# A change to a kernel

A Trainium2 kernel in Tile for eight cores. Each change is traced through the code before it is run; then its result is given, and at the end why.

## The kernel

This version passes the check below.

~~~python
from concourse import bass, mybir
from concourse.libnrt import PhysicalAddress, get_dma_mask_from_physical, logical_to_physical_core_id
from concourse.kernels.custom_comms.operand import DstId, remote_transfer
from concourse.masks import make_identity
F32 = mybir.dt.float32
BF = mybir.dt.bfloat16
ALU = mybir.AluOpType
AF = mybir.ActivationFunctionType
NT = 6272
WR = 896
def input_shard_spec():
    return {"x": (("core_a", "core_b"), None, "hbm", None)}
def chip_phys(arm):
    lg0 = arm.logical - arm.logical % 8
    return [logical_to_physical_core_id(lg, arm.node_id_4 & 1, trn_type="TRN2") for lg in range(lg0, lg0 + 8)]
def kernel(tc, ins, outs):
    nc = tc.nc
    x, out = ins["x"], outs[0]
    lpc = nc.allow_low_precision(reason="bf16 storage, fp32 accumulation")
    lpc.__enter__()
    V, A, P_, T = nc.vector, nc.scalar, nc.gpsimd, nc.tensor
    def mm(o, l, r, start=True, stop=True, tp=None):
        if tp is None:
            T.matmul(o, l, r, start=start, stop=stop)
        else:
            T.matmul(o, l, r, start=start, stop=stop, tile_position=tp)
    def exchange(dst, src):
        with tc.collective(replica_groups=[list(range(8))], shared_outs=[dst], sems=1) as cc:
            (recv,) = cc.sems
            inc = cc.remote_dma_broadcast_einops(dst, src, remote_sem=recv, repeat="R p f -> S p R f")
            cc.wait_inc(recv, inc, acquire=[dst])
    pid = V.partition_id()
    half = pid % 2
    pbase = (pid // 2) * 2
    itop = nc.s_assert_within(8 + half * (pid - 9), 0, 8)
    ibot = nc.s_assert_within(pid + 1 + half * (7 - pid), 0, 8)
    with tc.sbuf_pool(name="const", bufs=1) as cp:
        rows = cp.tile([32, 128], BF, name="rows")
        x1 = cp.tile([128, NT], BF, name="x1")
        t1 = cp.tile([128, NT], BF, name="t1")
        wq = cp.tile([128, 3, 128], BF, name="wq")
        wo = cp.tile([128, 128], BF, name="wo")
        W1 = cp.tile([128, 384], BF, name="W1")
        Wf1 = cp.tile([128, 1024], BF, name="Wf1")
        Wf2 = cp.tile([128, 8, 128], BF, name="Wf2")
        WP = cp.tile([128, 4, 128], BF, name="WP")
        dwb = cp.tile([128, 32, 9], BF, name="dwb")
        al = cp.tile([128, 2], BF, name="al")
        brow = cp.tile([128, 256], BF, name="brow")
        ident = cp.tile([128, 128], BF, name="ident")
        ones = cp.tile([128, 128], BF, name="ones")
        onesm = cp.tile([128, 1], BF, name="onesm")
        bones = cp.tile([128, 128], F32, name="bones")
        m01 = cp.tile([128, 2], F32, name="m01")
        ind = cp.tile([128, 2], BF, name="ind")
        mask16 = cp.tile([128, 32], F32, name="mask16")
        sm = cp.tile([128, 32], F32, name="sm")
        epsc = cp.tile([128, 1], F32, name="epsc")
        negC = cp.tile([128, 1], F32, name="negC")
        WqT = cp.tile([128, 384], BF, name="WqT")
        Wc = cp.tile([128, 384], BF, name="Wc")
        woT = cp.tile([128, 128], BF, name="woT")
        svec = cp.tile([128, 16], F32, name="svec")
        smb = cp.tile([128, 8], BF, name="smb")
        st1 = cp.tile([128, 2], F32, name="st1")
        e1 = cp.tile([128, 8, 2], F32, name="e1")
        st2 = cp.tile([128, 2], F32, name="st2")
        e2 = cp.tile([128, 8, 2], F32, name="e2")
        bst = cp.tile([128, 14, 6], F32, name="bst")
        bst2 = cp.tile([128, 14, 6], F32, name="bst2")
        vecs = [("L0_conv_ln_gamma", 1), ("L0_conv_ln_beta", 1), ("L0_conv_b_qkv", 3), ("L0_conv_b_out", 1),
                ("L1_conv_bqkv", 3), ("L1_conv_dw_b", 1), ("L1_conv_bproj", 1), ("L1_conv_bn1_g", 1),
                ("L1_conv_bn1_b", 1), ("L1_conv_bn1_m", 1), ("L1_conv_bn1_v", 1), ("L1_conv_bfc1", 8),
                ("L1_conv_bfc2", 1), ("L1_conv_bn2_g", 1), ("L1_conv_bn2_b", 1), ("L1_conv_bn2_m", 1),
                ("L1_conv_bn2_v", 1)]
        col = {}
        off = 0
        V.memset(rows[:], 0.0)
        for n, k in vecs:
            col[n] = off
            off += k
        def C(n, k=0):
            n = ("L0_conv_" if n in ("ln_gamma", "ln_beta", "b_qkv", "b_out") else "L1_conv_") + n
            return sm[:, col[n] + k:col[n] + k + 1]
        with tc.sbuf_pool(name="l0", bufs=1) as lp, tc.psum_pool(name="ps0", bufs=1) as pp:
            xs = lp.tile([128, NT], BF, name="xs")
            xf = x.rearrange("b c h w -> (b c) (h w)")
            A.dma_start(out=wq[:], in_=ins["L0_conv_w_qkv"].rearrange("(j p) c -> p j c", p=128))
            for k in range(7):
                nc.sync.dma_start(out=xs[:, k * WR:(k + 1) * WR], in_=xf[:, k * WR:(k + 1) * WR])
            for i, (n, k) in enumerate(vecs):
                (P_ if i < 6 else nc.sync).dma_start(out=rows[col[n]:col[n] + k, :], in_=ins[n].rearrange("(k p) -> k p", k=k))
            P_.dma_start(out=wo[:], in_=ins["L0_conv_w_out"][:, :])
            nc.sync.dma_start(out=W1[:], in_=ins["L1_conv_Wqkv"][:, :])
            nc.sync.dma_start(out=al[:, 0:1], in_=ins["L1_conv_alpha1"].rearrange("(o a) -> o a", o=1).to_broadcast([128, 1]))
            nc.sync.dma_start(out=al[:, 1:2], in_=ins["L1_conv_alpha2"].rearrange("(o a) -> o a", o=1).to_broadcast([128, 1]))
            nc.sync.dma_start(out=Wf1[:], in_=ins["L1_conv_Wfc1"][:, :])
            nc.sync.dma_start(out=Wf2[:], in_=ins["L1_conv_Wfc2"].rearrange("(m p) o -> p m o", p=128))
            for s in range(4):
                nc.sync.dma_start(out=WP[32 * s:32 * s + 32], in_=ins["L1_conv_Wproj"].rearrange("(i e) o -> e i o", e=32))
                nc.sync.dma_start(out=dwb[32 * s:32 * s + 32].rearrange("p e t -> p (e t)"),
                                  in_=ins["L1_conv_dw_w"][32 * s:32 * s + 32].rearrange("e o a b -> o (e a b)").to_broadcast([32, 288]))
            P_.memset(brow[:], 0.0)
            P_.dma_start(out=brow[0:1, :], in_=ins["L1_conv_bqkv"].rearrange("(o n) -> o n", o=1)[:, 128:384])
            make_identity(nc, ident[:])
            V.memset(ones[:], 1.0)
            V.memset(onesm[:], 1.0 / 128)
            V.memset(epsc[:], 1e-5)
            V.memset(negC[:], 0.0)
            V.memset(ind[:], 0.0)
            V.memset(ind[0:64, 0:1], 1.0)
            V.memset(ind[64:128, 1:2], 1.0)
            idf = lp.tile([128, 128], F32, name="idf")
            V.tensor_copy(idf[:], ident[:])
            b4 = lp.tile([128, 32], F32, name="b4")
            V.reduce_sum(b4[:], idf[:].rearrange("p (g k) -> p g k", k=4), axis=mybir.AxisListType.X)
            V.tensor_scalar(b4[:], b4[:], 0.125, None, op0=ALU.mult)
            V.tensor_copy(bones[:].rearrange("p (g k) -> p g k", k=4), b4[:].rearrange("p (g o) -> p g o", o=1).to_broadcast([128, 32, 4]))
            b16 = lp.tile([128, 8], F32, name="b16")
            V.reduce_sum(b16[:], idf[:].rearrange("p (g k) -> p g k", k=16), axis=mybir.AxisListType.X)
            V.reduce_sum(m01[:], b16[:].rearrange("p (j t) -> p t j", t=2), axis=mybir.AxisListType.X)
            V.tensor_scalar(mask16[:].rearrange("p (t k) -> p t k", t=2), m01[:].rearrange("p (t o) -> p t o", o=1).to_broadcast([128, 2, 16]), 0.25, None, op0=ALU.mult)
            def pa(nm="a"):
                return pp.tile([128, 512], F32, name=nm, tag="a", bufs=4)
            ND = 9
            asum = lp.tile([128, 2, 14 - ND], F32, name="asum")
            junk = lp.tile([128, 448], BF, name="junk")
            for i in range(ND):
                V.bn_stats(bst[:, i, :], xs[:, 448 * i:448 * i + 448])
            ps = pa()
            mm(ps[:, 0:32], rows[0:32, :], ident[0:32, 0:32])
            A.activation(sm[:], ps[:, 0:32], AF.Copy)
            ps = pa()
            for j in range(3):
                mm(ps[:, 128 * j:128 * j + 128], wq[:, j, :], ident[:])
            A.activation(WqT[:], ps[:, 0:384], AF.Copy)
            Wg = lp.tile([128, 384], F32, name="Wg")
            A.activation(Wg[:], ps[:, 0:384], AF.Copy, scale=C("ln_gamma"))
            cent = lp.tile([128, 128], F32, name="cent")
            P_.tensor_scalar(cent[:], idf[:], -1.0 / 128, None, op0=ALU.add)
            ps = pa()
            mm(ps[:, 0:384], cent[:], Wg[:])
            A.activation(Wc[:, 0:128], ps[:, 0:128], AF.Copy, scale=0.25)
            A.activation(Wc[:, 128:256], ps[:, 128:256], AF.Copy)
            WvP = lp.tile([128, 2, 4, 16], BF, name="WvP")
            A.activation(WvP[:].rearrange("c p j d -> c j p d"), ps[:, 256:384].rearrange("c (j p d) -> c j p d", j=4, p=2), AF.Copy)
            P_.tensor_copy(smb[:, 0:1], C("ln_beta"))
            ps = pa()
            mm(ps[:, 0:1], WqT[:, 0:128], smb[:, 0:1])
            mm(ps[:, 1:2], WqT[:, 256:384], smb[:, 0:1])
            mm(ps[:, 128:256], wo[:], ident[:])
            A.activation(woT[:], ps[:, 128:256], AF.Copy)
            bq = svec[:, 0:1]
            V.tensor_scalar(bq, ps[:, 0:1], C("b_qkv", 0), 0.25, op0=ALU.add, op1=ALU.mult)
            V.tensor_scalar(smb[:, 1:2], ps[:, 1:2], C("b_qkv", 2), None, op0=ALU.add)
            ps = pa()
            mm(ps[:, 0:1], woT[:], smb[:, 1:2])
            bo = svec[:, 1:2]
            V.tensor_scalar(bo, ps[:, 0:1], C("b_out"), None, op0=ALU.add)
            def gn_scale(e, s_ap, nb_ap, tag):
                w = lp.tile([128, 8], F32, name="gnw" + tag)
                V.tensor_tensor(w[:, 0:2], e[:, bass.ds(pbase, 1), :].rearrange("p a f -> p (a f)"),
                                e[:, bass.ds(pbase + 1, 1), :].rearrange("p a f -> p (a f)"), op=ALU.add)
                p = pa()
                mm(p[:, 0:2], bones[:], w[:, 0:2])
                V.tensor_copy(w[:, 2:4], p[:, 0:2])
                V.scalar_tensor_tensor(w[:, 4:5], w[:, 2:3], w[:, 2:3], w[:, 3:4], op0=ALU.mult, op1=ALU.subtract)
                V.tensor_scalar(w[:, 4:5], w[:, 4:5], -1.0, 0.0, op0=ALU.mult, op1=ALU.max)
                A.activation(w[:, 5:6], w[:, 4:5], AF.Ln, bias=epsc[:])
                A.activation(s_ap, w[:, 5:6], AF.Exp, scale=-0.5)
                V.scalar_tensor_tensor(nb_ap, w[:, 2:3], -1.0, s_ap, op0=ALU.mult, op1=ALU.mult)
            def stats_out(bs, st, tag):
                mv = lp.tile([128, 2], F32, name="mv" + tag)
                V.bn_aggr(mv[:], bs[:])
                V.tensor_copy(st[:, 0:1], mv[:, 0:1])
                V.scalar_tensor_tensor(st[:, 1:2], mv[:, 0:1], mv[:, 0:1], mv[:, 1:2], op0=ALU.mult, op1=ALU.add)
            for i in range(14 - ND):
                sl = slice(448 * (ND + i), 448 * (ND + i) + 448)
                A.activation(junk[:], xs[:, sl], AF.Identity, accum_out=asum[:, 0, i:i + 1])
                A.activation(junk[:], xs[:, sl], AF.Square, accum_out=asum[:, 1, i:i + 1])
            mv1 = lp.tile([128, 6], F32, name="mv1")
            V.bn_aggr(mv1[:, 0:2], bst[:, 0:ND, :])
            V.scalar_tensor_tensor(mv1[:, 1:2], mv1[:, 0:1], mv1[:, 0:1], mv1[:, 1:2], op0=ALU.mult, op1=ALU.add)
            V.tensor_scalar(mv1[:, 2:4], mv1[:, 0:2], ND / 14.0, None, op0=ALU.mult)
            V.reduce_sum(mv1[:, 4:6], asum[:], axis=mybir.AxisListType.X)
            V.scalar_tensor_tensor(st1[:], mv1[:, 4:6], 1.0 / NT, mv1[:, 2:4], op0=ALU.mult, op1=ALU.add)
            exchange(e1[:], st1[:])
            s1, o1 = svec[:, 2:3], svec[:, 3:4]
            gn_scale(e1, s1, o1, "1")
            NV = 2
            Vb = [lp.tile([128, 14, 4, 32], BF, name=f"Vb{i}") for i in range(NV)]
            for i in range(NV):
                P_.memset(Vb[i][:], 0.0)
            st = [dict() for _ in range(7)]
            GR = [(0, 8), (8, 6)]
            def tl(k, nm, shape, bufs, dt=BF):
                st[k][nm] = lp.tile(shape, dt, name=nm, tag=nm, bufs=bufs)
                return st[k][nm]
            def A1(k):
                g = tl(k, "g", [128, WR], 3)
                sq = tl(k, "sq", [128, WR], 2)
                V.tensor_scalar(g[:], xs[:, k * WR:(k + 1) * WR], s1, o1, op0=ALU.mult, op1=ALU.add)
                (V if k == 0 else P_).tensor_tensor(sq[:], g[:], g[:], op=ALU.mult)
            def A2(k):
                g, sq = st[k]["g"], st[k]["sq"]
                ps = pa()
                for c in range(7):
                    mm(ps[:, c:c + 1], g[:, 128 * c:128 * c + 128], onesm[:])
                for c in range(7):
                    mm(ps[:, 8 + c:9 + c], sq[:, 128 * c:128 * c + 128], onesm[:])
                ln = tl(k, "ln", [128, 3, 8], 2, F32)
                rs = tl(k, "rs", [128, 8], 2)
                V.tensor_copy(ln[:, 0, 0:7], ps[:, 0:7])
                V.tensor_tensor(ln[:, 1, 0:7], ln[:, 0, 0:7], ln[:, 0, 0:7], op=ALU.mult)
                V.tensor_tensor(ln[:, 1, 0:7], ps[:, 8:15], ln[:, 1, 0:7], op=ALU.subtract)
                V.tensor_scalar(ln[:, 1, 0:7], ln[:, 1, 0:7], 0.0, None, op0=ALU.max)
                A.activation(ln[:, 2, 0:7], ln[:, 1, 0:7], AF.Ln, bias=epsc[:])
                A.activation(rs[:, 0:7], ln[:, 2, 0:7], AF.Exp, scale=-0.5)
            def spread(ps, lo, col):
                t = lo
                while t < lo + 448:
                    c = t // 128
                    e = min(lo + 448, 128 * c + 128)
                    mm(ps[:, t - lo:e - lo], col(c), ident[:, t - 128 * c:e - 128 * c])
                    t = e
            def A3(k):
                g, rs = st[k]["g"], st[k]["rs"]
                xn = tl(k, "xn", [128, WR], 2)
                xnv = xn[:].rearrange("p (w r c) -> p r w c", r=8, c=8)
                for hh in range(2):
                    ps = pa()
                    lo = 448 * hh
                    spread(ps, lo, lambda c: rs[:, c:c + 1].to_broadcast([128, 128]))
                    V.tensor_tensor(xnv[:, 4 * hh:4 * hh + 4], g[:, lo:lo + 448].rearrange("p (r w c) -> p r w c", r=4, c=8),
                                    ps[:, 0:448].rearrange("p (r w c) -> p r w c", r=4, c=8), op=ALU.mult)
            def QK(k, hh):
                w0, nw = GR[hh]
                lo, n = 64 * w0, 64 * nw
                xn = st[k]["xn"]
                if hh == 0:
                    tl(k, "Q", [128, WR], 2)
                    tl(k, "Km", [128, 14, 2, 64], 2)
                Q, Km = st[k]["Q"], st[k]["Km"]
                ps = pa()
                mm(ps[:, 0:n], Wc[:, 128:256], xn[:, lo:lo + n])
                ks = lp.tile([128, 512], BF, name="ks", tag="ks", bufs=2)
                A.activation(ks[:, 0:n], ps[:, 0:n], AF.Copy)
                kv = ks[:, 0:n].rearrange("p (w t) -> p w t", t=64)
                P_.tensor_scalar(Km[:, w0:w0 + nw, 0, :], kv, m01[:, 0:1], None, op0=ALU.mult)
                V.tensor_scalar(Km[:, w0:w0 + nw, 1, :], kv, m01[:, 1:2], None, op0=ALU.mult)
                ps = pa()
                mm(ps[:, 0:n], Wc[:, 0:128], xn[:, lo:lo + n])
                A.activation(Q[:, lo:lo + n], ps[:, 0:n], AF.Identity, bias=bq)
            def VV(k, hh):
                w0, nw = GR[hh]
                lo, n = 64 * w0, 64 * nw
                xn = st[k]["xn"]
                vb = Vb[k % NV]
                ps = pa()
                for w in range(nw):
                    for p in range(2):
                        mm(ps[64 * p:64 * p + 64, 64 * w:64 * w + 64], xn[:, lo + 64 * w:lo + 64 * w + 64],
                           WvP[:, p].rearrange("c j d -> c (j d)"), tp=(0, 64 * p))
                vc = lp.tile([128, 512], BF, name="vc", tag="vc", bufs=2)
                V.tensor_copy(vc[:, 0:n], ps[:, 0:n])
                vcv = vc[:, 0:n].rearrange("p (w j d) -> p w j d", j=4, d=16)
                P_.tensor_copy(vb[0:64, w0:w0 + nw, :, 0:16], vcv[0:64])
                P_.tensor_copy(vb[64:128, w0:w0 + nw, :, 16:32], vcv[64:128])
            def SE(k, hh, jj):
                w0, nw = GR[hh]
                n = 64 * nw
                Q, Km = st[k]["Q"], st[k]["Km"]
                if jj == 0:
                    st[k]["P%d" % hh] = lp.tile([128, 4, n], BF, name="P%d" % hh, tag="P%d" % hh, bufs=2)
                Ph = st[k]["P%d" % hh]
                sp = pp.tile([128, 2, 512], F32, name="s", tag="s", bufs=2)
                for w in range(nw):
                    for j2 in range(2):
                        j = 2 * jj + j2
                        mm(sp[:, j2, 64 * w:64 * w + 64], Km[32 * j:32 * j + 32, w0 + w].rearrange("p a t -> p (a t)"),
                           Q[32 * j:32 * j + 32, 64 * (w0 + w):64 * (w0 + w) + 64], tp=(32 * j, 0))
                A.activation(Ph[:, 2 * jj:2 * jj + 2, :], sp[:, :, 0:n], AF.Exp, bias=negC[:])
            def PV(k, hh):
                w0, nw = GR[hh]
                lo, n = 64 * w0, 64 * nw
                Ph, vb = st[k]["P%d" % hh], Vb[k % NV]
                if hh == 0:
                    tl(k, "osb", [128, WR], 2)
                po = pa()
                for w in range(nw):
                    for j in range(4):
                        mm(po[32 * j:32 * j + 32, 64 * w:64 * w + 64], vb[:, w0 + w, j, :], Ph[:, j, 64 * w:64 * w + 64], tp=(0, 32 * j))
                A.activation(st[k]["osb"][:, lo:lo + n], po[:, 0:n], AF.Copy)
            def ZZ(k):
                zp = pa()
                for hh in range(2):
                    w0, nw = GR[hh]
                    Ph = st[k]["P%d" % hh]
                    for pr in range(nw // 2):
                        for j in range(4):
                            c = 8 * (w0 // 2 + pr) + 2 * j
                            mm(zp[:, c:c + 2], Ph[:, j, 128 * pr:128 * pr + 128], ind[:])
                rz = tl(k, "rz", [128, 56], 2)
                V.reciprocal(rz[:], zp[:, 0:56])
                rzx = tl(k, "rzx", [128, 7, 128], 2)
                P_.tensor_copy(rzx[:].rearrange("p a (h d) -> p (a h) d", d=16), rz[:].rearrange("p (h o) -> p h o", o=1).to_broadcast([128, 56, 16]))
            def NO(k):
                rzx, o_sb = st[k]["rzx"], st[k]["osb"]
                on = tl(k, "on", [128, WR], 2)
                for hh in range(2):
                    lo = 448 * hh
                    ps = pa()
                    spread(ps, lo, lambda c: rzx[:, c, :])
                    V.tensor_tensor(on[:, lo:lo + 448], o_sb[:, lo:lo + 448], ps[:, 0:448], op=ALU.mult)
            def PR(k):
                onv = st[k]["on"][:].rearrange("p (w r c) -> p r w c", r=8, c=8)
                for hh in range(2):
                    lo = k * WR + 448 * hh
                    ps = pa()
                    mm(ps[:, 0:448], woT[:], onv[:, 4 * hh:4 * hh + 4])
                    V.scalar_tensor_tensor(x1[:, lo:lo + 448], ps[:, 0:448], bo, xs[:, lo:lo + 448], op0=ALU.add, op1=ALU.add)
                    V.bn_stats(bst2[:, 2 * k + hh, :], x1[:, lo:lo + 448])
            def do(f, k, *a):
                if 0 <= k < 7:
                    f(k, *a)
            for t in range(-3, 8):
                do(SE, t, 0, 0)
                do(SE, t, 0, 1)
                do(PV, t - 1, 1)
                do(ZZ, t - 1)
                do(QK, t + 1, 0)
                do(A2, t + 2)
                do(SE, t, 1, 0)
                do(VV, t + 1, 0)
                do(NO, t - 1)
                do(SE, t, 1, 1)
                do(PV, t, 0)
                do(QK, t + 1, 1)
                do(VV, t + 1, 1)
                do(A3, t + 2)
                do(PR, t - 1)
                do(A1, t + 3)
            stats_out(bst2, st2, "2")
            exchange(e2[:], st2[:])
            s2, o2 = svec[:, 4:5], svec[:, 5:6]
            gn_scale(e2, s2, o2, "2")
        l1ctx = tc.sbuf_pool(name="l1", bufs=1)
        lp = l1ctx.__enter__()
        with tc.psum_pool(name="ps1", bufs=1) as pp:
            W1s = lp.tile([128, 384], BF, name="W1s")
            BR = lp.tile([128, 256], BF, name="BR")
            V.tensor_scalar(W1s[:], W1[:], s2, None, op0=ALU.mult)
            V.scalar_tensor_tensor(BR[:], W1[:, 128:384], o2, brow[:], op0=ALU.mult, op1=ALU.add)
            V.tensor_copy(smb[:, 2:3], o2)
            cs = lp.tile([128, 8], F32, name="cs")
            a1, a2, x1a, x1b, c2 = (svec[:, 6:7], svec[:, 7:8], svec[:, 8:9], svec[:, 9:10], svec[:, 10:11])
            bq1 = svec[:, 11:12]
            wpr = lp.tile([128, 128], BF, name="wpr")
            nc.sync.dma_start(out=wpr[:], in_=ins["L1_conv_Wproj"][:, :])
            alf = lp.tile([128, 2], F32, name="alf")
            V.tensor_copy(alf[:], al[:])
            for n, (bn, a_) in enumerate((("bn1", a1), ("bn2", a2))):
                A.activation(cs[:, 0:1], C(bn + "_v"), AF.Ln, bias=epsc[:])
                A.activation(cs[:, 1:2], cs[:, 0:1], AF.Exp, scale=-0.5)
                V.tensor_tensor(cs[:, 2:3], cs[:, 1:2], C(bn + "_g"), op=ALU.mult)
                V.tensor_tensor(a_, cs[:, 2:3], alf[:, n:n + 1], op=ALU.add)
                V.tensor_tensor(cs[:, 3:4], cs[:, 2:3], C(bn + "_m"), op=ALU.mult)
                V.tensor_tensor(cs[:, 4 + n:5 + n], C(bn + "_b"), cs[:, 3:4], op=ALU.subtract)
            V.scalar_tensor_tensor(c2, C("bfc2"), a2, cs[:, 5:6], op0=ALU.mult, op1=ALU.add)
            V.tensor_copy(smb[:, 3:4], C("dw_b"))
            ps = pp.tile([128, 512], F32, name="k", tag="k", bufs=1)
            mm(ps[:, 0:1], W1[:, 0:128], smb[:, 2:3])
            mm(ps[:, 1:2], wpr[:], smb[:, 3:4])
            V.tensor_tensor(bq1, ps[:, 0:1], C("bqkv", 0), op=ALU.add)
            V.tensor_tensor(cs[:, 6:7], ps[:, 1:2], C("bproj"), op=ALU.add)
            V.tensor_tensor(cs[:, 6:7], cs[:, 6:7], o2, op=ALU.add)
            V.scalar_tensor_tensor(x1b, cs[:, 6:7], a1, cs[:, 4:5], op0=ALU.mult, op1=ALU.add)
            V.tensor_tensor(x1a, a1, s2, op=ALU.mult)
            qp = lp.tile([128, 58, 114], BF, name="qp")
            P_.memset(qp[:, :, 0:1], 0.0)
            P_.memset(qp[:, :, 113:114], 0.0)
            pay = lp.tile([128, 256], BF, name="pay")
            e3 = lp.tile([128, 9, 256], BF, name="e3")
            P_.memset(e3[:, 8, :], 0.0)
            pctx = pp.tile([128, 128], F32, name="ctx", tag="ctx", bufs=1)
            def qproj(t):
                ps = pp.tile([128, 512], F32, name="q", tag="q", bufs=2)
                mm(ps[:, 0:448], W1s[:, 0:128], x1[:, 448 * t:448 * t + 448])
                A.activation(qp[:, 1 + 4 * t:5 + 4 * t, 1:113], ps[:, 0:448].rearrange("p (r c) -> p r c", c=112), AF.Relu, bias=bq1)
            qproj(0)
            qproj(13)
            P_.tensor_copy(pay[:, 32:144], qp[:, 1, 1:113])
            P_.tensor_copy(pay[:, 144:256], qp[:, 56, 1:113])
            for gidx in range(13):
                cks = list(range(4 * gidx, min(49, 4 * gidx + 4)))
                n = len(cks)
                ps = pp.tile([128, 4, 256], F32, name="kv", tag="kv", bufs=2)
                for i, c in enumerate(cks):
                    mm(ps[:, i, :], x1[:, 128 * c:128 * c + 128], W1s[:, 128:384], stop=False)
                    mm(ps[:, i, :], ones[:], BR[:], start=False)
                kk = lp.tile([128, 4, 128], BF, name="kk", tag="kk", bufs=3)
                vv = lp.tile([128, 4, 128], BF, name="vv", tag="vv", bufs=3)
                A.activation(kk[:, 0:n, :], ps[:, 0:n, 0:128], AF.Relu)
                V.tensor_copy(vv[:, 0:n, :], ps[:, 0:n, 128:256])
                for i, c in enumerate(cks):
                    mm(pctx[:], kk[:, i, :], vv[:, i, :], start=(c == 0), stop=(c == 48))
            for i in range(4):
                sl = slice(32 * i, 32 * i + 32)
                V.tensor_tensor(pay[sl, 0:32], pctx[sl, sl], mask16[sl, :], op=ALU.mult)
            exchange(e3[:, 0:8, :], pay[:])
            for t in range(1, 13):
                qproj(t)
            V.tensor_copy(qp[:, 0, 1:113], e3[:, bass.ds(itop, 1), 144:256].rearrange("p a n -> p (a n)"))
            V.tensor_copy(qp[:, 57, 1:113], e3[:, bass.ds(ibot, 1), 32:144].rearrange("p a n -> p (a n)"))
            cx = lp.tile([128, 32], F32, name="cx")
            V.tensor_tensor(cx[:], e3[:, bass.ds(pbase, 1), 0:32].rearrange("p a n -> p (a n)"),
                            e3[:, bass.ds(pbase + 1, 1), 0:32].rearrange("p a n -> p (a n)"), op=ALU.add)
            Wt = lp.tile([128, 9, 32], BF, name="Wt")
            V.tensor_tensor(Wt[:], dwb[:].rearrange("p e t -> p t e"), cx[:].rearrange("p (o e) -> p o e", o=1).to_broadcast([128, 9, 32]), op=ALU.mult)
            xsc = lp.tile([128, NT], BF, name="xsc")
            for k in range(7):
                P_.tensor_scalar(xsc[:, k * WR:(k + 1) * WR], x1[:, k * WR:(k + 1) * WR], x1a, x1b, op0=ALU.mult, op1=ALU.add)
        with tc.psum_pool(name="ps2", bufs=1) as pp:
            for u in range(4):
                ns = 4 if u < 3 else 2
                pc = pp.tile([128, 4, 512], F32, name="pc", tag="pc", bufs=1)
                for tap in range(9):
                    dy, dx = tap // 3, tap % 3
                    for i in range(4):
                        for s in range(ns):
                            r0 = 16 * u + 4 * s + dy
                            mm(pc[32 * s:32 * s + 32, i, 0:448], Wt[32 * i:32 * i + 32, tap, :],
                               qp[32 * i:32 * i + 32, r0:r0 + 4, dx:dx + 112], start=(tap == 0), stop=(tap == 8), tp=(32 * i, 32 * s))
                im = lp.tile([128, 4, 448], BF, name="im", tag="im", bufs=2)
                A.activation(im[0:32 * ns], pc[0:32 * ns, :, 0:448], AF.Copy)
                pr = pp.tile([128, 4, 512], F32, name="pr", tag="pr", bufs=1)
                for i in range(4):
                    for s in range(ns):
                        mm(pr[:, s, 0:448], WP[32 * s:32 * s + 32, i, :], im[32 * s:32 * s + 32, i, :], start=(i == 0), stop=(i == 3), tp=(32 * s, 0))
                sl = slice(1792 * u, 1792 * u + 448 * ns)
                V.scalar_tensor_tensor(t1[:, sl].rearrange("p (s n) -> p s n", s=ns), pr[:, 0:ns, 0:448], a1,
                                       xsc[:, sl].rearrange("p (s n) -> p s n", s=ns), op0=ALU.mult, op1=ALU.add)
        for k in range(7):
            P_.tensor_scalar(x1[:, k * WR:(k + 1) * WR], x1[:, k * WR:(k + 1) * WR], c2, None, op0=ALU.add)
        l1ctx.__exit__(None, None, None)
        ffn_phase(tc, nc, mm, x1, t1, Wf1, Wf2, C, a2, out)
def ffn_phase(tc, nc, mm, x1, t1, Wf1, Wf2, C, a2, out):
    V, A = nc.vector, nc.scalar
    NCH = 7
    CW = NT // NCH
    with tc.sbuf_pool(name="ffn", bufs=1) as fp, tc.psum_pool(name="ps3", bufs=1) as pp:
        ys = [fp.tile([128, CW], BF, name=f"y{k}") for k in range(NCH)]
        rv = [fp.tile([128, 8, CW], BF, name=f"rv{k}") for k in range(NCH)]
        of = out.rearrange("b c (s h) w -> c b s (h w)", s=2)
        with tc.collective(replica_groups=[list(range(8))], shared_outs=[r[:] for r in rv], sems=NCH) as cc:
            for k in range(NCH):
                lo = CW * k
                h = fp.tile([128, 8, CW], BF, name="h", tag="h", bufs=2)
                r = fp.tile([128, CW], BF, name="r", tag="r", bufs=2)
                V.scalar_tensor_tensor(r[:], t1[:, lo:lo + CW], a2, x1[:, lo:lo + CW], op0=ALU.mult, op1=ALU.add)
                for m in range(8):
                    ps = pp.tile([128, 2, 512], F32, name="f1", tag="f1", bufs=3)
                    for s in range(2):
                        mm(ps[:, s, 0:448], Wf1[:, 128 * m:128 * m + 128], t1[:, lo + 448 * s:lo + 448 * s + 448])
                    A.activation(h[:, m, :].rearrange("p (s n) -> p s n", s=2), ps[:, :, 0:448], AF.Gelu, bias=C("bfc1", m))
                for s in range(2):
                    p2 = pp.tile([128, 512], F32, name="f2", tag="f2", bufs=2)
                    for m in range(8):
                        mm(p2[:, 0:448], Wf2[:, m, :], h[:, m, 448 * s:448 * s + 448], start=(m == 0), stop=(m == 7))
                    V.scalar_tensor_tensor(ys[k][:, 448 * s:448 * s + 448], p2[:, 0:448], a2, r[:, 448 * s:448 * s + 448], op0=ALU.mult, op1=ALU.add)
            for arm in tc.SwitchCoreId([mybir.EngineType.Pool, mybir.EngineType.SP], n=128):
                phys_of = chip_phys(arm)
                me = arm.logical % 8
                pa = PhysicalAddress.from_phys(phys_of[0])
                mask = get_dma_mask_from_physical(arm.pa.phys, phys_of[0])
                for k in range(NCH):
                    cc.remote_dma_fused([remote_transfer(dst_ids=[DstId(rid=pa.rid, pnc=pa.pnc)], dma_engine_mask=mask,
                                                         remote_sem=cc.sems[k].sem, src=ys[k][:], dst=rv[k][:, me])])
                if me == 0:
                    tot = sum(bin(get_dma_mask_from_physical(p, phys_of[0])).count("1") for p in phys_of)
                    for k in range(NCH):
                        cc.wait_inc(cc.sems[k], tot, acquire=[rv[k][:]])
                        for b in range(4):
                            nc.sync.dma_start(out=of[:, b, :, k * CW:(k + 1) * CW], in_=rv[k][:, 2 * b:2 * b + 2, :])
~~~

## The check

Each version is built for the chip and then run in the instruction-level simulator with its race detector on. The run must end, and the outputs must be finite and agree with the reference within bounds. A version can fail by a data race, a semaphore race, a deadlock, NaN or inf, wrong values, a read of memory that it has not written, or a refusal by the build. The simulator fills memory that was never written with NaN and refuses most reads of bytes that still belong to an earlier tile. Tile gives a tile its slot at its first write; tiles of one tag take their slots in the order in which the code first writes them, while other ready work may be reordered; a deadlock over slots is found when the kernel is built. The race detector takes semaphore waits and drains, with what follows from them, as order. Queue order serves between TensorE's matmuls and transposes, except in the row-tile case below; on another engine it does not order a compute instruction's write after an earlier compute instruction's read, whatever the distance. It also counts as data races, when nothing orders them, two engines on one PSUM bank and 32-partition quadrant, reads included; two matmuls from different row tiles of one tiling mode into one bank and quadrant; and two Pool instructions in which different Q7 cores both read or both write the same 16 partitions, the cores being counted from each operand's start partition. A wait on an engine's compute instruction covers its earlier compute instructions. Most reads of SBUF or PSUM bytes last written under another tensor's name are refused, padding included.

## Change 1, to the kernel above

~~~diff
--- before.py
+++ after.py
@@ -35,7 +35,9 @@
     itop = nc.s_assert_within(8 + half * (pid - 9), 0, 8)
     ibot = nc.s_assert_within(pid + 1 + half * (7 - pid), 0, 8)
     with tc.sbuf_pool(name="const", bufs=1) as cp:
-        rows = cp.tile([32, 128], BF, name="rows")
+        rows = cp.tile([22, 128], BF, name="rows")
+        rows0 = cp.tile([6, 128], BF, name="rows0")
+        wpr = cp.tile([128, 128], BF, name="wpr")
         x1 = cp.tile([128, NT], BF, name="x1")
         t1 = cp.tile([128, NT], BF, name="t1")
         wq = cp.tile([128, 3, 128], BF, name="wq")
@@ -55,6 +57,7 @@
         ind = cp.tile([128, 2], BF, name="ind")
         mask16 = cp.tile([128, 32], F32, name="mask16")
         sm = cp.tile([128, 32], F32, name="sm")
+        sm0 = cp.tile([128, 6], F32, name="sm0")
         epsc = cp.tile([128, 1], F32, name="epsc")
         negC = cp.tile([128, 1], F32, name="negC")
         WqT = cp.tile([128, 384], BF, name="WqT")
@@ -75,73 +78,99 @@
                 ("L1_conv_bn2_v", 1)]
         col = {}
         off = 0
-        V.memset(rows[:], 0.0)
+        P_.memset(brow[:], 0.0)
         for n, k in vecs:
             col[n] = off
             off += k
         def C(n, k=0):
             n = ("L0_conv_" if n in ("ln_gamma", "ln_beta", "b_qkv", "b_out") else "L1_conv_") + n
-            return sm[:, col[n] + k:col[n] + k + 1]
+            return (sm0 if col[n] < 6 else sm)[:, col[n] + k:col[n] + k + 1]
         with tc.sbuf_pool(name="l0", bufs=1) as lp, tc.psum_pool(name="ps0", bufs=1) as pp:
             xs = lp.tile([128, NT], BF, name="xs")
             xf = x.rearrange("b c h w -> (b c) (h w)")
+            make_identity(nc, ident[:])
             A.dma_start(out=wq[:], in_=ins["L0_conv_w_qkv"].rearrange("(j p) c -> p j c", p=128))
             for k in range(7):
                 nc.sync.dma_start(out=xs[:, k * WR:(k + 1) * WR], in_=xf[:, k * WR:(k + 1) * WR])
             for i, (n, k) in enumerate(vecs):
-                (P_ if i < 6 else nc.sync).dma_start(out=rows[col[n]:col[n] + k, :], in_=ins[n].rearrange("(k p) -> k p", k=k))
-            P_.dma_start(out=wo[:], in_=ins["L0_conv_w_out"][:, :])
+                if i < 4:
+                    A.dma_start(out=rows0[col[n]:col[n] + k, :], in_=ins[n].rearrange("(k p) -> k p", k=k))
+            A.dma_start(out=wo[:], in_=ins["L0_conv_w_out"][:, :])
+            A.preload_act_table_set("natural_log_exp_and_others")
+            for i, (n, k) in enumerate(vecs):
+                if i >= 4:
+                    nc.sync.dma_start(out=rows[col[n] - 6:col[n] - 6 + k, :], in_=ins[n].rearrange("(k p) -> k p", k=k))
             nc.sync.dma_start(out=W1[:], in_=ins["L1_conv_Wqkv"][:, :])
             nc.sync.dma_start(out=al[:, 0:1], in_=ins["L1_conv_alpha1"].rearrange("(o a) -> o a", o=1).to_broadcast([128, 1]))
             nc.sync.dma_start(out=al[:, 1:2], in_=ins["L1_conv_alpha2"].rearrange("(o a) -> o a", o=1).to_broadcast([128, 1]))
+            nc.sync.dma_start(out=brow[0:1, :], in_=ins["L1_conv_bqkv"].rearrange("(o n) -> o n", o=1)[:, 128:384])
+            nc.sync.dma_start(out=wpr[:], in_=ins["L1_conv_Wproj"][:, :])
             nc.sync.dma_start(out=Wf1[:], in_=ins["L1_conv_Wfc1"][:, :])
             nc.sync.dma_start(out=Wf2[:], in_=ins["L1_conv_Wfc2"].rearrange("(m p) o -> p m o", p=128))
             for s in range(4):
                 nc.sync.dma_start(out=WP[32 * s:32 * s + 32], in_=ins["L1_conv_Wproj"].rearrange("(i e) o -> e i o", e=32))
                 nc.sync.dma_start(out=dwb[32 * s:32 * s + 32].rearrange("p e t -> p (e t)"),
                                   in_=ins["L1_conv_dw_w"][32 * s:32 * s + 32].rearrange("e o a b -> o (e a b)").to_broadcast([32, 288]))
-            P_.memset(brow[:], 0.0)
-            P_.dma_start(out=brow[0:1, :], in_=ins["L1_conv_bqkv"].rearrange("(o n) -> o n", o=1)[:, 128:384])
-            make_identity(nc, ident[:])
-            V.memset(ones[:], 1.0)
+            NV = 2
+            Vb = [lp.tile([128, 14, 4, 32], BF, name=f"Vb{i}") for i in range(NV)]
+            idf = lp.tile([128, 128], F32, name="idf")
+            cent = lp.tile([128, 128], F32, name="cent")
+            P_.tensor_copy(idf[:], ident[:])
+            P_.tensor_scalar(cent[:], ident[:], -1.0 / 128, None, op0=ALU.add)
+            for i in range(NV):
+                P_.memset(Vb[i][:], 0.0)
             V.memset(onesm[:], 1.0 / 128)
             V.memset(epsc[:], 1e-5)
             V.memset(negC[:], 0.0)
             V.memset(ind[:], 0.0)
             V.memset(ind[0:64, 0:1], 1.0)
             V.memset(ind[64:128, 1:2], 1.0)
-            idf = lp.tile([128, 128], F32, name="idf")
-            V.tensor_copy(idf[:], ident[:])
-            b4 = lp.tile([128, 32], F32, name="b4")
-            V.reduce_sum(b4[:], idf[:].rearrange("p (g k) -> p g k", k=4), axis=mybir.AxisListType.X)
-            V.tensor_scalar(b4[:], b4[:], 0.125, None, op0=ALU.mult)
-            V.tensor_copy(bones[:].rearrange("p (g k) -> p g k", k=4), b4[:].rearrange("p (g o) -> p g o", o=1).to_broadcast([128, 32, 4]))
-            b16 = lp.tile([128, 8], F32, name="b16")
-            V.reduce_sum(b16[:], idf[:].rearrange("p (g k) -> p g k", k=16), axis=mybir.AxisListType.X)
-            V.reduce_sum(m01[:], b16[:].rearrange("p (j t) -> p t j", t=2), axis=mybir.AxisListType.X)
-            V.tensor_scalar(mask16[:].rearrange("p (t k) -> p t k", t=2), m01[:].rearrange("p (t o) -> p t o", o=1).to_broadcast([128, 2, 16]), 0.25, None, op0=ALU.mult)
+            def masks():
+                V.memset(ones[:], 1.0)
+                b4 = lp.tile([128, 32], F32, name="b4")
+                V.reduce_sum(b4[:], idf[:].rearrange("p (g k) -> p g k", k=4), axis=mybir.AxisListType.X)
+                b16 = lp.tile([128, 8], F32, name="b16")
+                V.reduce_sum(b16[:], idf[:].rearrange("p (g k) -> p g k", k=16), axis=mybir.AxisListType.X)
+                V.tensor_scalar(b4[:], b4[:], 0.125, None, op0=ALU.mult)
+                V.reduce_sum(m01[:], b16[:].rearrange("p (j t) -> p t j", t=2), axis=mybir.AxisListType.X)
+                V.tensor_copy(bones[:].rearrange("p (g k) -> p g k", k=4), b4[:].rearrange("p (g o) -> p g o", o=1).to_broadcast([128, 32, 4]))
+                V.tensor_scalar(mask16[:].rearrange("p (t k) -> p t k", t=2), m01[:].rearrange("p (t o) -> p t o", o=1).to_broadcast([128, 2, 16]), 0.25, None, op0=ALU.mult)
             def pa(nm="a"):
                 return pp.tile([128, 512], F32, name=nm, tag="a", bufs=4)
-            ND = 9
-            asum = lp.tile([128, 2, 14 - ND], F32, name="asum")
-            junk = lp.tile([128, 448], BF, name="junk")
-            for i in range(ND):
-                V.bn_stats(bst[:, i, :], xs[:, 448 * i:448 * i + 448])
+            APC = [1, 3, 5, 8, 11]
+            DPC = [i for i in range(14) if i not in APC]
+            NA, ND = len(APC), len(DPC)
+            asum = lp.tile([128, 2, NA], F32, name="asum")
+            junk = lp.tile([128, 2 * NA, 448], BF, name="junk")
+            for n, i in enumerate(DPC):
+                V.bn_stats(bst[:, n, :], xs[:, 448 * i:448 * i + 448])
+            for n, i in enumerate(APC):
+                sl = slice(448 * i, 448 * i + 448)
+                A.activation(junk[:, 2 * n, :], xs[:, sl], AF.Identity, accum_out=asum[:, 0, n:n + 1])
+                A.activation(junk[:, 2 * n + 1, :], xs[:, sl], AF.Square, accum_out=asum[:, 1, n:n + 1])
+            mv1 = lp.tile([128, 6], F32, name="mv1")
+            V.bn_aggr(mv1[:, 0:2], bst[:, 0:ND, :])
+            V.reduce_sum(mv1[:, 4:6], asum[:], axis=mybir.AxisListType.X)
+            V.scalar_tensor_tensor(mv1[:, 1:2], mv1[:, 0:1], mv1[:, 0:1], mv1[:, 1:2], op0=ALU.mult, op1=ALU.add)
+            V.tensor_scalar(mv1[:, 2:4], mv1[:, 0:2], ND / 14.0, None, op0=ALU.mult)
+            V.scalar_tensor_tensor(st1[:], mv1[:, 4:6], 1.0 / NT, mv1[:, 2:4], op0=ALU.mult, op1=ALU.add)
+            masks()
             ps = pa()
-            mm(ps[:, 0:32], rows[0:32, :], ident[0:32, 0:32])
-            A.activation(sm[:], ps[:, 0:32], AF.Copy)
+            mm(ps[:, 0:6], rows0[:], ident[0:6, 0:6])
+            A.activation(sm0[:], ps[:, 0:6], AF.Copy)
+            psr = pa()
+            mm(psr[:, 0:22], rows[:], ident[0:22, 0:22])
             ps = pa()
             for j in range(3):
                 mm(ps[:, 128 * j:128 * j + 128], wq[:, j, :], ident[:])
             A.activation(WqT[:], ps[:, 0:384], AF.Copy)
             Wg = lp.tile([128, 384], F32, name="Wg")
             A.activation(Wg[:], ps[:, 0:384], AF.Copy, scale=C("ln_gamma"))
-            cent = lp.tile([128, 128], F32, name="cent")
-            P_.tensor_scalar(cent[:], idf[:], -1.0 / 128, None, op0=ALU.add)
             ps = pa()
             mm(ps[:, 0:384], cent[:], Wg[:])
             A.activation(Wc[:, 0:128], ps[:, 0:128], AF.Copy, scale=0.25)
             A.activation(Wc[:, 128:256], ps[:, 128:256], AF.Copy)
+            A.activation(sm[:, 6:28], psr[:, 0:22], AF.Copy)
             WvP = lp.tile([128, 2, 4, 16], BF, name="WvP")
             A.activation(WvP[:].rearrange("c p j d -> c j p d"), ps[:, 256:384].rearrange("c (j p d) -> c j p d", j=4, p=2), AF.Copy)
             P_.tensor_copy(smb[:, 0:1], C("ln_beta"))
@@ -174,23 +203,9 @@
                 V.bn_aggr(mv[:], bs[:])
                 V.tensor_copy(st[:, 0:1], mv[:, 0:1])
                 V.scalar_tensor_tensor(st[:, 1:2], mv[:, 0:1], mv[:, 0:1], mv[:, 1:2], op0=ALU.mult, op1=ALU.add)
-            for i in range(14 - ND):
-                sl = slice(448 * (ND + i), 448 * (ND + i) + 448)
-                A.activation(junk[:], xs[:, sl], AF.Identity, accum_out=asum[:, 0, i:i + 1])
-                A.activation(junk[:], xs[:, sl], AF.Square, accum_out=asum[:, 1, i:i + 1])
-            mv1 = lp.tile([128, 6], F32, name="mv1")
-            V.bn_aggr(mv1[:, 0:2], bst[:, 0:ND, :])
-            V.scalar_tensor_tensor(mv1[:, 1:2], mv1[:, 0:1], mv1[:, 0:1], mv1[:, 1:2], op0=ALU.mult, op1=ALU.add)
-            V.tensor_scalar(mv1[:, 2:4], mv1[:, 0:2], ND / 14.0, None, op0=ALU.mult)
-            V.reduce_sum(mv1[:, 4:6], asum[:], axis=mybir.AxisListType.X)
-            V.scalar_tensor_tensor(st1[:], mv1[:, 4:6], 1.0 / NT, mv1[:, 2:4], op0=ALU.mult, op1=ALU.add)
             exchange(e1[:], st1[:])
             s1, o1 = svec[:, 2:3], svec[:, 3:4]
             gn_scale(e1, s1, o1, "1")
-            NV = 2
-            Vb = [lp.tile([128, 14, 4, 32], BF, name=f"Vb{i}") for i in range(NV)]
-            for i in range(NV):
-                P_.memset(Vb[i][:], 0.0)
             st = [dict() for _ in range(7)]
             GR = [(0, 8), (8, 6)]
             def tl(k, nm, shape, bufs, dt=BF):
@@ -199,8 +214,8 @@
             def A1(k):
                 g = tl(k, "g", [128, WR], 3)
                 sq = tl(k, "sq", [128, WR], 2)
-                V.tensor_scalar(g[:], xs[:, k * WR:(k + 1) * WR], s1, o1, op0=ALU.mult, op1=ALU.add)
-                (V if k == 0 else P_).tensor_tensor(sq[:], g[:], g[:], op=ALU.mult)
+                (V if k < 2 else P_).tensor_scalar(g[:], xs[:, k * WR:(k + 1) * WR], s1, o1, op0=ALU.mult, op1=ALU.add)
+                (V if k < 2 else P_).tensor_tensor(sq[:], g[:], g[:], op=ALU.mult)
             def A2(k):
                 g, sq = st[k]["g"], st[k]["sq"]
                 ps = pa()
@@ -246,7 +261,7 @@
                 ks = lp.tile([128, 512], BF, name="ks", tag="ks", bufs=2)
                 A.activation(ks[:, 0:n], ps[:, 0:n], AF.Copy)
                 kv = ks[:, 0:n].rearrange("p (w t) -> p w t", t=64)
-                P_.tensor_scalar(Km[:, w0:w0 + nw, 0, :], kv, m01[:, 0:1], None, op0=ALU.mult)
+                V.tensor_scalar(Km[:, w0:w0 + nw, 0, :], kv, m01[:, 0:1], None, op0=ALU.mult)
                 V.tensor_scalar(Km[:, w0:w0 + nw, 1, :], kv, m01[:, 1:2], None, op0=ALU.mult)
                 ps = pa()
                 mm(ps[:, 0:n], Wc[:, 0:128], xn[:, lo:lo + n])
@@ -355,8 +370,6 @@
             cs = lp.tile([128, 8], F32, name="cs")
             a1, a2, x1a, x1b, c2 = (svec[:, 6:7], svec[:, 7:8], svec[:, 8:9], svec[:, 9:10], svec[:, 10:11])
             bq1 = svec[:, 11:12]
-            wpr = lp.tile([128, 128], BF, name="wpr")
-            nc.sync.dma_start(out=wpr[:], in_=ins["L1_conv_Wproj"][:, :])
             alf = lp.tile([128, 2], F32, name="alf")
             V.tensor_copy(alf[:], al[:])
             for n, (bn, a_) in enumerate((("bn1", a1), ("bn2", a2))):
~~~

### Trace

1. The hunks in order.
 - `rows` shrinks to [22,128]; `rows0` [6,128], `wpr` [128,128] and `sm0` [128,6] join the const pool.
 - `V.memset(rows[:], 0.0)` goes; the Pool memset of `brow` moves up; `C` picks `sm0` for columns below 6.
 - `make_identity` moves first. Parameter loads are regrouped onto ACT and SP; `A.preload_act_table_set(...)` is new.
 - `Vb`, `idf` and `cent` move up and onto Pool; the mask arithmetic becomes `masks()`.
 - The statistics split becomes APC/DPC, with `junk` [128,10,448].
 - The parameter transpose becomes two matmuls into two "a" tiles (`ps`, `psr`).
 - The old statistics and `Vb` blocks are removed. `A1` uses V for k<2 and Pool otherwise, and the first `Km` half moves to V.
 - The `wpr` load leaves the l1 pool.

2. Column arithmetic. The `vecs` offsets run ln_gamma 0, ln_beta 1, b_qkv 2..4, b_out 5, bqkv 6..8, dw_b 9, bproj 10, bn1 11..14, bfc1 15..22, bfc2 23, bn2 24..27. The first four names fill rows 0..5 of `rows0`, all six. The rest go to `rows[col[n] - 6 ...]`, rows 0..21, all 22. Is the removed memset missed? The matmuls read `rows0[:]` and `rows[:]`, exactly the loaded rows, so no unwritten byte enters. Rows 28..31, which needed zeros, no longer exist.

3. Readers of `sm`. Only `sm[:, 6:28]` is written, from `psr[:, 0:22]`, width 22 on both sides. Could some read touch columns 0..5 or 28..31? Every read goes through `C`. `C("b_qkv", 2)` is `sm0[:, 4:5]`, `C("b_out")` is `sm0[:, 5:6]`, `C("bfc1", 7)` is `sm[:, 22:23]`, and the last is `sm[:, 27:28]`. The test uses `col[n]` without k, but b_qkv ends at 4, so no entry straddles the split.

4. Transposes. `mm(ps[:, 0:6], rows0[:], ident[0:6, 0:6])` has K=6, M=128, N=6; the second has K=22, N=22. Both operands start at partition 0 and are bf16. Each output has its own bank. Could partial row tiles meet another row tile in a bank? The next user of either slot comes after ACT's read of it, and that read follows the matmul, so the two are ordered by the slot's release.

5. Slots of tag "a", 4 buffers. First writes: `rows0` result, `psr`, the wq result, the cent result, then the `smb` result. The fifth takes the slot of the first, free after `A.activation(sm0[:], ...)`. `psr` is read by `A.activation(sm[:, 6:28], ...)`, which waits only for its matmul; that waits for SP loads and `ident`. Nothing in this chain waits for a later "a" tile, so no cycle. PSUM stays at 4 + 2·2 = 8 banks.

6. Loads. Do the moves from Pool to ACT or SP introduce a cast, which the Trainium skill restricts to the Pool queue? Input dtypes are not printed. The passing code already loads x, `w_qkv`, `Wqkv` and bproj by SP or ACT into BF tiles without a cast, so those are bf16 in DRAM. For ln_gamma, ln_beta, b_qkv, b_out, w_out, bqkv and dw_b the printed lines give no dtype; a mixture within one drawn input set would be odd. This is left as a small risk.

7. `brow`. Pool zeroes all 128 partitions, then SP writes `brow[0:1, :]`. It is one tile with two tracked writers, so the DMA waits for the memset. The reader is in l1.

8. `A.preload_act_table_set("natural_log_exp_and_others")`. The set name matches a shipped set. The method's definition is not printed. It touches no tile. Table loads for later functions are placed as needed in any case, so no later function runs from a set that lacks it.

9. `idf` and `cent` on Pool read `ident` bf16 and write F32; both SBUF, legal for Pool. `cent` = I − 1/128, as before. Do Pool's cores cross partitions? All of these operands start at partition 0, so each core rereads its own 16 partitions. How `make_identity` splits is not shown, but it starts at the tile's first partition.

10. `Vb`. The memset starts at partition 0; `VV` later writes `vb[64:128, ...]` from start 64, so different cores write the same partitions. Is there an order? Tile tracks the write-after-write. Also Pool's `P_.tensor_copy(smb[:, 0:1], C("ln_beta"))` follows the memsets in the code; TensorE waits for that copy, V reads its product, and V's later `vc` copy is what Pool waits for before `VV`'s writes. Ordered.

11. Statistics. APC = [1,3,5,8,11], DPC the other nine, NA=5, ND=9. `bst[:, 0..8]` is written and `bst[:, 0:ND, :]` read. First DVE trip n=0 is piece 0, a middle one n=4 is piece 6, the last n=8 is piece 13. ACT: n=0 piece 1, n=4 piece 11 with `junk` slices 8 and 9. `mv1[:, 0:2]` is mean and variance, turned to E[x²], scaled 9/14; `asum` sums are scaled 1/6272. Together that is the mean over 14·448 = 6272. The moved `reduce_sum` writes columns 4:6, disjoint from the others.

12. `masks()`. It runs before any user: `bones` in `gn_scale`, `m01` in `QK`, `mask16` and `ones` in l1. `b4` is summed, scaled by 0.125, then broadcast, in the right data order; `b16` precedes `m01`, which precedes `mask16`.

13. `A1`. For k=0,1 V writes `g` and `sq`; for k=2..6 Pool does, with F32 pointer scalars s1, o1, a form already used for `xsc`. Does `g` with 3 buffers lock? At t=0, `g3` needs the slot of `g0`, whose last read, `A3(0)`, was at t=-2. At t=3, `g6` needs `g3`, read by `A3(3)` at t=1. `sq3` needs `sq1`, read by `A2(1)` at t=-1. The releases lie behind in the code, and the changed writer engine gets its wait from the slot release.

14. `Km`. V now writes both halves of a window group: indices 0 and 1 of the third axis, disjoint. TensorE's read in `SE` waits for V. Scalar `m01[:, 0:1]` is F32 as before. No PSUM operand is moved to Pool anywhere.

15. `wpr`. Loaded by SP into the const tile and read by `mm(ps[:, 1:2], wpr[:], smb[:, 3:4])`: one name, written before it is read.

16. Space. Const grows by about 0.5 KiB, l0 by about 8 KiB for `junk`. Const about 38 KB plus l0 about 85 KB is about 123 KB. In the FFN: `ys` 12544 + `rv` 100352 + `h` 28672 + `r` 3584 = 145152, plus const gives about 183 KB. Both lie under about 208 KiB.

17. Weighing. No fault was found on the printed lines. The riskiest new access is the split parameter table; `sm[:, 6:28]` with `C` choosing `sm0` below 6 closes it. What remains open is the unseen preload method and the unprinted input dtypes. The forecast is a pass.

Verdict before the run: it passes the check (chance of passing: 84 in 100).

### Result

The version passed the check.

## Why change 1 passed

A near version read memory that it had not written, or went out of bounds:

~~~text
concourse.bass_interp.WorkerFailure: Worker process crashed during simulation: 1 (exit code 1), 2 (exit code 1), 3 (exit code 1), 4 (exit code 1), 5 (exit code 1), 6 (exit code 1), 7 (exit code 1), 8 (exit code 1)
Worker 1 raised RuntimeError: Attempt to read data for sbuf tensor rows_145 (id: 6) accessed memory that's partially uninitialized
(The other workers' errors are in this exception's `raised`, and on stderr.)
~~~

From that version to this one:

~~~diff
--- before.py
+++ after.py
@@ -36,5 +36,5 @@
     ibot = nc.s_assert_within(pid + 1 + half * (7 - pid), 0, 8)
     with tc.sbuf_pool(name="const", bufs=1) as cp:
-        rows = cp.tile([26, 128], BF, name="rows")
+        rows = cp.tile([22, 128], BF, name="rows")
         rows0 = cp.tile([6, 128], BF, name="rows0")
         wpr = cp.tile([128, 128], BF, name="wpr")
@@ -160,5 +160,5 @@
             A.activation(sm0[:], ps[:, 0:6], AF.Copy)
             psr = pa()
-            mm(psr[:, 0:26], rows[:], ident[0:26, 0:26])
+            mm(psr[:, 0:22], rows[:], ident[0:22, 0:22])
             ps = pa()
             for j in range(3):
@@ -171,5 +171,5 @@
             A.activation(Wc[:, 0:128], ps[:, 0:128], AF.Copy, scale=0.25)
             A.activation(Wc[:, 128:256], ps[:, 128:256], AF.Copy)
-            A.activation(sm[:, 6:32], psr[:, 0:26], AF.Copy)
+            A.activation(sm[:, 6:28], psr[:, 0:22], AF.Copy)
             WvP = lp.tile([128, 2, 4, 16], BF, name="WvP")
             A.activation(WvP[:].rearrange("c p j d -> c j p d"), ps[:, 256:384].rearrange("c (j p d) -> c j p d", j=4, p=2), AF.Copy)
~~~

The easiest place to break is the new `rows` tile once `V.memset(rows[:], 0.0)` is gone: only DMAs write it now, so every row the transpose reads must be a loaded row. Offsets 6 to 27 of `vecs` hold 3+1+1+4+8+1+4 = 22 rows, and `rows[col[n] - 6:col[n] - 6 + k, :]` fills 0 to 21. The line that keeps it right is `mm(psr[:, 0:22], rows[:], ident[0:22, 0:22])`, on a tile of shape `[22, 128]`. `rows0` is likewise filled by the first four names, six rows.

The near version declared 26 rows and read all of them, so rows 22 to 25 had no writer. Its message names exactly that tile: `rows_145` "partially uninitialized". Before the change, the memset gave rows 28 to 31 of the 32-row tile their zeros.

The copy `sm[:, 6:28]` has the matching width, and `C` reads no column of `sm` beyond 27, so nothing needs the four dropped columns. The rule is the check's own: memory that was never written holds NaN, and the message shows the read being refused.

On a chip. No chip run of this version is shown, and a pass in the simulator leaves that open.

The trace in hindsight. The forecast was right. Steps 2 and 3 decided it: six plus 22 loaded rows, and no `sm` read outside columns 6 to 27. Step 11 is false in one count: "a middle one n=4 is piece 6"; DPC is 0, 2, 4, 6, 7, 9, 10, 12, 13, so n=4 is piece 7 (piece 6 is n=3). The 14·448 total is unaffected. Step 1 is also loose: of `Vb`, `idf` and `cent`, only `idf` moves onto Pool; the `Vb` memsets and `cent` were on Pool already. Step 6 rested on unprinted dtypes and step 8 on an unprinted preload method; the pass settles both doubts for the build and simulator. The pool sums, slots and PSUM banks recount correctly. Step 17 named the split table as the riskiest access, though it looked at `sm`; the near version failed one step earlier, at the read of `rows`, which feeds it.

To carry over. When a change removes a memset of a tile that DMAs fill only in part, count the rows the remaining loads write and compare that with the rows each reader takes, including a matmul over the whole tile.
